# A change to a kernel

A Trainium2 kernel in raw Bass. Each change is traced through the code before it is run; then its result is given, and at the end why.

## The inputs

From the reference program:

~~~python
kernel_name = 'mk_seq_postln_d1_jaxref_r4_17ef04'
~~~

The reference program's inputs, by name, type and shape:

~~~text
L0_attn_x: float32 [32, 512, 256]
L0_attn_Wk: float32 [256, 256]
L0_attn_Wv: float32 [256, 256]
L0_attn_Wr: float32 [256, 256]
L0_attn_Wo: float32 [256, 256]
L0_attn_spatial_decay: float32 [256]
L0_attn_spatial_first: float32 [256]
L0_attn_mix_k: float32 [256]
L0_attn_mix_v: float32 [256]
L0_attn_mix_r: float32 [256]
L0_ffn_attention_mask: float32 [4, 1, 1024, 1024]
L0_ffn_position_ids: int32 [4, 1024]
L0_ffn_router_w: float32 [256, 1]
L0_ffn_router_b: float32 [1]
L0_ffn_wq: float32 [256, 256]
L0_ffn_wk: float32 [256, 256]
L0_ffn_wv: float32 [256, 256]
L0_ffn_wo: float32 [256, 256]
L0_ffn_w1: float32 [256, 1024]
L0_ffn_w2: float32 [1024, 256]
L0_ffn_ln1: float32 [256]
L0_ffn_ln2: float32 [256]
~~~

## The kernel

This version passes the check below. Parts that the changes do not touch are left out, as marked.

~~~python
import concourse.bass as bass
from concourse import mybir
from contextlib import ExitStack
import numpy as np
def rwkv_then_selected_block_kernel(nc, x_tok, x_chan, w_attn, columns, mask_rows, positions,
                                    router_w, router_b, w_qk, w_v, w_o, w_up, w_down,
                                    out):
    fp32 = mybir.dt.float32
    i32 = mybir.dt.int32
    u32 = mybir.dt.uint32
    ALU = mybir.AluOpType
    ACT = mybir.ActivationFunctionType
    AX = mybir.AxisListType
    P = 128
    B, T, C = x_tok.shape
    CC = C // P
    TJ = T // P
    HALF = C // 4
    EPS = 1e-5
    RING = 4
    DEN_EXP = 32
    LN2 = 0.6931471805599453
    K = T // 8
    KC = K - 1
    NP = B // 2
    H, HD = 16, 16
    F = w_up.shape[1]
    FC = F // P
    GP = 2
    NG = NP // GP
    MB = mask_rows.shape[0] // 2 // 1024
    TWO_PI_INV = 0.15915494309189535
    C1, C2, C3 = 6.28125, 0.0019340515136718750, 1.2556659146474e-06
    PI = 3.1415925
    HALF_PI = 1.5707963267948966
    MAGIC = 12582912.0
    NEG = -3.0e38
    ctx = ExitStack()
    with ctx:
        def sb(name, shape, dt=fp32):
            return ctx.enter_context(nc.sbuf_tensor(name, shape, dt))
        def sem(name):
            return ctx.enter_context(nc.semaphore(name))
# ... lines 44 to 68 left out
        ARENA = 29400
        arena = sb("arena", [P, ARENA])
        top = [0]
        def place(*shape):
            n = 1
            for s in shape:
                n *= s
            a = arena[:, top[0]:top[0] + n]
            top[0] += n
            assert top[0] <= ARENA, top[0]
            if len(shape) == 2:
                a = a.rearrange("p (a b) -> p a b", b=shape[1])
            elif len(shape) == 3:
                a = a.rearrange("p (a b c) -> p a b c", b=shape[1], c=shape[2])
            return a
        def both(*shape):
            return [place(*shape), place(*shape)]
# ... lines 86 to 102 left out
        ps = ctx.enter_context(nc.psum_tensor("ps", [P, 8, 512], fp32))
# ... lines 104 to 106 left out
        def place_half(a, b):
            piece = halves[:, half_sum[0]:half_sum[0] + a * b].rearrange("p (a b) -> p a b", b=b)
            half_sum[0] += a * b
            assert half_sum[0] <= 8704
            return piece
# ... lines 112 to 212 left out
        t2_done = sem("t2_done")
        s2_done = sem("s2_done")
        nm_done = sem("nm_done")
        norm_done = sem("norm_done")
        rows_done = sem("rows_done")
        sel_made = sem("sel_made")
        values_kept = sem("values_kept")
# ... lines 220 to 247 left out
        mall_done = sem("mall_done")
        zeros_made = sem("zeros_made")
        spread_made = sem("spread_made")
        hn_made = sem("hn_made")
        hn_turned = sem("hn_turned")
        hnT_done = sem("hnT_done")
        qk_ready = sem("qk_ready")
        v_ready2 = sem("v_ready2")
        rope_done = sem("rope_done")
        vblk_done = sem("vblk_done")
        qk_turned = sem("qk_turned")
        qT_done = sem("qT_done")
        kblk_done = sem("kblk_done")
        scores_ready = sem("scores_ready")
        s_done = sem("s_done")
        mx_done = sem("mx_done")
        sub_done = sem("sub_done")
        exp_done = sem("exp_done")
        p_turned = sem("p_turned")
        pT_done = sem("pT_done")
        pv_ready = sem("pv_ready")
        rd_done = sem("rd_done")
        o_done = sem("o_done")
        o_turned = sem("o_turned")
        oT_done = sem("oT_done")
        wo_ready = sem("wo_ready")
        x1_done = sem("x1_done")
        w_split = sem("w_split")
        w_rounded = sem("w_rounded")
        xl_split = sem("xl_split")
        xl_rest = sem("xl_rest")
        g_split = sem("g_split")
        g_rest = sem("g_rest")
        ssq2_done = sem("ssq2_done")
        ln2_done = sem("ln2_done")
        rstd2_done = sem("rstd2_done")
        hn2_made = sem("hn2_made")
        hn2_turned = sem("hn2_turned")
        h2T_done = sem("h2T_done")
        up_ready = sem("up_ready")
        gelu_done = sem("gelu_done")
        dn_ready = sem("dn_ready")
        x2_done = sem("x2_done")
        x2_read = sem("x2_read")
        x2_weighted = sem("x2_weighted")
        fbn_done = sem("fbn_done")
        fag_done = sem("fag_done")
        fvar_done = sem("fvar_done")
        fpow_done = sem("fpow_done")
        outr_done = sem("outr_done")
        scattered = sem("scattered")
        rows_in = sem("rows_in")
        mrow_in = [sem(f"mrow_in{k}") for k in range(4)]
        chan_v = x_chan.rearrange("b (c p) t -> b p c t", p=P)
        tok_v = x_tok.rearrange("b (p j) c -> b p j c", j=TJ)
        out_v = out.rearrange("b (p j) c -> b p j c", j=TJ)
        out_rows = out.rearrange("b t c -> (b t) c")
        def rstd_of(tile, at):
            return tile[:, at.n:at.n + 1] if isinstance(at.n, int) else tile[:, bass.ts(at.n, 1)]
        def pair_at(g, i):
            return slice(GP * g.n + i, GP * g.n + i + 1) if isinstance(g.n, int) else bass.ds(g.n * GP + i, 1)
        def first_part_over(eng):
            for k in range(RING):
                eng.wait_ge(row_out[k], 16 * (B // RING))
        block = ctx.enter_context(nc.Block())
        DEPTH = 3
        def periods(eng, period):
            for k in range(RING):
                period(At(0, k))
            with eng.Fori(1, B // RING) as i:
                for k in range(RING):
                    period(At(i, k))
            for k in range(DEPTH):
                period(At(B // RING, k))
        class At:
            def __init__(self, i, k, ring=RING):
                self.i, self.k, self.ring = i + k // ring, k % ring, ring
                self.n = self.i * ring + self.k
                self.par, self.turn = self.k % 2, self.i * (ring // 2) + self.k // 2
            def back(self, d):
                return At(self.i, self.k - d, self.ring)
            def exists(self):
                return not isinstance(self.n, int) or 0 <= self.n < B
            def below(self, count):
                return not isinstance(self.n, int) or self.n < count
            def is_pair(self, back):
                return not isinstance(self.n, int) or 0 <= self.n - back < NP
            def had(self, d):
                return not isinstance(self.n, int) or self.n >= d
        def pairs(eng, period):
            for k in range(RING):
                period(At(0, k))
            with eng.Fori(1, NP // RING - 1) as i:
                for k in range(RING):
                    period(At(i, k))
            for k in range(RING + 4):
                period(At(NP // RING - 1, k))
        def by_twos(eng, count, step):
            for k in range(2):
                step(At(0, k, 2))
            with eng.Fori(1, count // 2 - 1) as i:
                for k in range(2):
                    step(At(i, k, 2))
            for k in range(2):
                step(At(count // 2 - 1, k, 2))
        def ahead(eng, period):
            for k in range(RING):
                period(At(0, k))
            with eng.Fori(1, NP // RING - 1) as i:
                for k in range(RING):
                    period(At(i, k))
            for k in range(RING):
                period(At(NP // RING - 1, k))
        def plain(eng, step):
            for k in range(RING):
                step(At(0, k))
            with eng.Fori(1, NP // RING) as i:
                for k in range(RING):
                    step(At(i, k))
        @block.sync
        def _(sp):
            sp.dma_start(cols[:, :], columns).then_inc(small_in, 16)
            sp.dma_start(rwb[:, :], router_w.rearrange("(a c) -> a c", a=1).to_broadcast([P, C])).then_inc(small_in, 16)
            sp.dma_start(ptok[:, :, :], positions.rearrange("(b t) a -> b (t a)", b=MB)[:, 0:T].rearrange("b (p j) -> p b j", j=TJ)).then_inc(pos_in, 16)
            sp.dma_start(rbb[:, :], router_b.rearrange("(a c) -> a c", a=1).to_broadcast([P, 1])).then_inc(small_in, 16)
            def load_channels(s):
                if s.had(RING):
                    sp.wait_ge(r_ready, s.n - (RING - 1))
                else:
                    sp.wait_ge(edges_zero, 2 * RING)
                sp.dma_start(xs[s.k][0:HALF, 1:T], x_chan[s.n, 0:HALF, 0:T - 1]).then_inc(chan_in[s.k], 16)
                sp.dma_start(xs[s.k][HALF:P, 0:T - 1], x_chan[s.n, HALF:P, 1:T]).then_inc(chan_in[s.k], 16)
                sp.dma_start(xc[s.k][:, :, :], chan_v[s.n]).then_inc(chan_in[s.k], 16)
            def load_tokens(s):
                if s.had(RING):
                    sp.wait_ge(row_out[s.k], 16 * s.i)
                sp.dma_start(xt[s.k][:, :, :], tok_v[s.n]).then_inc(tok_in[s.k], 16)
            def period(at):
                if at.back(-2).exists():
                    load_channels(at.back(-2))
                if at.exists():
                    load_tokens(at)
            load_channels(At(0, 0))
            sp.dma_start(wa[:, :, :, :], w_attn.rearrange("m (c p) o -> p m c o", p=P)).then_inc(w_in, 16)
            load_channels(At(0, 1))
            for k in range(RING):
                period(At(0, k))
            for dst, src in ((wqk, w_qk), (wv, w_v), (wo, w_o), (wup, w_up), (wdn, w_down)):
                sp.dma_start(dst[:, :, :], src.rearrange("(c p) o -> p c o", p=P)).then_inc(w2_in, 16)
            with sp.Fori(1, B // RING - 1) as i:
                for k in range(RING):
                    period(At(i, k))
            for k in range(RING):
                period(At(B // RING - 1, k))
        @block.gpsimd
        def _(pool):
            g = nc.gpsimd
            g.memset(ident[:, :], 0.0).then_inc(ident_made, 1)
            pool.wait_ge(ident_made, 1)
            g.affine_select(out=ident[:, :], in_=ident[:, :], compare_op=ALU.not_equal, fill=1.0,
                            base=0, pattern=[[-1, P]], channel_multiplier=1).then_inc(ident_made, 1)
            g.memset(mhalf[:, :], -0.5).then_inc(consts_made, 1)
            g.memset(phalf[:, :], 0.5).then_inc(consts_made, 1)
            g.memset(ones[:, :], 1.0).then_inc(consts_made, 1)
            g.memset(lnbias[:, 0:1], -DEN_EXP * LN2).then_inc(consts_made, 1)
            g.memset(lnbias[:, 1:2], 1e-6).then_inc(consts_made, 1)
            g.iota(bcol_i[:, :], pattern=[[0, 1]], base=0, channel_multiplier=1).then_inc(b_iota, 1)
            for d in range(HD // 2):
                g.memset(inv[:, d:d + 1], float(1.0 / np.float32(10000.0) ** np.float32(2.0 * d / HD))).then_inc(inv_made, 1)
            g.memset(blk[:, :], 0.25).then_inc(blk_made, 1)
            pool.wait_ge(blk_made, 1)
            g.affine_select(out=blk[:, :], in_=blk[:, :], compare_op=ALU.is_ge, fill=0.0, base=0,
                            pattern=[[-HD, P // HD]], channel_multiplier=1).then_inc(blk_made, 1)
            pool.wait_ge(blk_made, 2)
            g.affine_select(out=blk[:, :], in_=blk[:, :], compare_op=ALU.is_ge, fill=0.0, base=HD - 1,
                            pattern=[[HD, P // HD]], channel_multiplier=-1).then_inc(blk_made, 1)
            pool.wait_ge(consts_made, 5)
            pool.wait_ge(small_in, 3 * 16)
            def differences_of(s):
                pool.wait_ge(chan_in[s.k], 48 * (s.i + 1))
                g.tensor_tensor(diff[:, :], xc[s.k][:, 0, :], xs[s.k][:, :], ALU.subtract).then_inc(diff_made, 1)
            def mixes_of(s):
                pool.wait_ge(scaled, s.n + 1)
                for m in range(3):
                    last = g.tensor_tensor(xm[s.par][:, m, :], xm[s.par][:, m, :], xs[s.k][:, :], ALU.add)
                last.then_inc(mixed, 1)
            def rest_of_x(s):
                pool.wait_ge(xl_split, s.n + 1)
                g.tensor_tensor(xl_lo[s.par][:, 0, :], xc[s.k][:, 1, :], xl_hi[s.par][:, 0, :].bitcast(fp32), ALU.subtract).then_inc(xl_rest, 1)
            def rest_of_g(s):
                pool.wait_ge(g_split, s.n + 1)
                if s.had(2):
                    pool.wait_ge(y_ready, s.n - 1)
                g.tensor_tensor(gg_lo[s.par][:, :, :], gg[s.par][:, :, :], gg_hi[s.par][:, :, :].bitcast(fp32), ALU.subtract).then_inc(g_rest, 1)
            def log_sum_of(s):
                pool.wait_ge(ls_done, s.n + 1)
                g.tensor_tensor(ld[s.par][:, :, :], ld[s.par][:, :, :], er[s.par][:, :, :], ALU.add).then_inc(sum_done, 1)
            def scale_of(s):
                pool.wait_ge(t2_done, s.n + 1)
                if s.had(2):
                    pool.wait_ge(rows_done, s.n - 1)
                g.tensor_tensor(stat[s.par][:, :, S1:S2 + 1], stat[s.par][:, :, VE:VN + 1], mhalf[:, 0:2 * TJ].rearrange("p (j a) -> p j a", a=2), ALU.pow).then_inc(s2_done, 1)
            differences_of(At(0, 0))
            rest_of_x(At(0, 0))
            mixes_of(At(0, 0))
            def period(at):
                nxt = at.back(-1)
                if nxt.exists():
                    differences_of(nxt)
                if at.had(1) and at.back(1).exists():
                    log_sum_of(at.back(1))
                if at.had(3) and at.back(3).exists():
                    scale_of(at.back(3))
                if at.had(2) and at.back(2).exists():
                    rest_of_g(at.back(2))
                if nxt.exists():
                    rest_of_x(nxt)
                    mixes_of(nxt)
            for k in range(RING):
                period(At(0, k))
            with pool.Fori(1, B // RING - 1) as i:
                for k in range(RING):
                    period(At(i, k))
            for k in range(RING + DEPTH):
                period(At(B // RING - 1, k))
            def store_group(n):
                pool.wait_ge(outr_done, n + 1)
                for q in range(GP * n, GP * (n + 1)):
                    g.indirect_dma_start(out_rows, bass.IndirectOffsetOnAxis(ap=row_i[:, q:q + 1], axis=0),
                                         outr[:, q, :], None).then_inc(scattered, 16)
            pool.wait_ge(idx_ready, 2)
            first_part_over(pool)
            for q in range(NP):
                g.indirect_dma_start(xsel[:, q, :], None, out_rows,
                                     bass.IndirectOffsetOnAxis(ap=row_i[:, q:q + 1], axis=0)).then_inc(rows_in, 16)
            for q in range(NP):
                if q >= RING:
                    pool.wait_ge(mt_turned, q - RING + 1)
                g.indirect_dma_start(mrow[q % RING], None, mask_rows,
                                     bass.IndirectOffsetOnAxis(ap=msk_i[:, q:q + 1], axis=0)).then_inc(mrow_in[q % RING], 16)
            for g_ in range(NG):
                pool.wait_ge(fvar_done, g_ + 1)
                g.tensor_tensor(fst[:, g_ % 2, :, 9], fst[:, g_ % 2, :, 8], mhalf[:, 0:GP], ALU.pow).then_inc(fpow_done, 1)
                if g_ >= 1:
                    store_group(g_ - 1)
            store_group(NG - 1)
            pool.wait_ge(scattered, 16 * NP)
        @block.tensor
        def _(pe):
            mm = nc.tensor.matmul
            def projections(s):
                pe.wait_ge(mixed, s.n + 1)
                pe.wait_ge(xl_rest, s.n + 1)
                for m, ps, ready, used in ((0, psK, k_ready, ek_done), (1, psV, v_ready, ekv_done), (2, psR, r_ready, er_done)):
                    if s.had(1):
                        pe.wait_ge(used, s.n)
                    for o in range(CC):
                        chunk = slice(o * P, (o + 1) * P)
                        mm(ps[:, o, :], wa[:, m, 0, chunk], xm[s.par][:, m, :], start=True, stop=False)
                        for t, (w, x) in enumerate(((wlast_hi, xl_hi), (wlast_hi, xl_lo), (wlast_lo, xl_hi))):
                            last = mm(ps[:, o, :], w[:, m, chunk], x[s.par][:, 0, :], start=False, stop=(t == 2))
                    last.then_inc(ready, 1)
            def outputs(s):
                pe.wait_ge(g_rest, s.n + 1)
                if s.had(1):
                    pe.wait_ge(y_added, s.n)
                for j in range(TJ):
                    for c in range(CC):
                        for t, (x, w) in enumerate(((gg_hi, wout_hi), (gg_hi, wout_lo), (gg_lo, wout_hi))):
                            last = mm(psY[:, j, :], x[s.par][:, c, j * P:(j + 1) * P], w[:, c, :],
                                      start=(c == 0 and t == 0), stop=(c == CC - 1 and t == 2))
                last.then_inc(y_ready, 1)
            def period(at):
                if at.exists():
                    projections(at)
                if at.had(2) and at.back(2).exists():
                    outputs(at.back(2))
            pe.wait_ge(w_in, 16)
# ... lines 526 to 534 left out
            def slots_turn(i):
                for h in range(2):
                    last = mm(ps[h * K:(h + 1) * K, 5 + i // 2, i * NP:(i + 1) * NP], slots4[:, i, :], ident[0:B, h:B:2], start=True, stop=True)
                return last
# ... lines 539 to 547 left out
            def pick_values(at):
                pe.wait_ge(oh_made, at.n + 1)
                if at.had(2):
                    pe.wait_ge(values_kept, at.n - 1)
                for j in range(TJ):
                    last = mm(ps[:, 6 + at.par, 0:4], oh[:, at.n, j, :], tokval[:, 2 * at.n:2 * at.n + 2, j, :],
                              start=(j == 0), stop=(j == TJ - 1))
                last.then_inc(values_picked, 1)
            def mask_turn(at):
                pe.wait_ge(mrow_in[at.k], 16 * (at.i + 1))
                if at.had(2):
                    pe.wait_ge(mt_copied, at.n - 1)
                for j in range(TJ):
                    last = nc.tensor.transpose(ps[:, at.par, j * P:(j + 1) * P],
                                               mrow[at.k].rearrange("p (q j) -> p j q", j=TJ)[:, j, :], ident[:, :])
                last.then_inc(mt_turned, 1)
            def mask_pick(at):
                pe.wait_ge(mt_copied, at.n + 1)
                if at.had(2):
                    pe.wait_ge(mall_done, at.n - 1)
                for j in range(TJ):
                    last = mm(ps[:, 2 + at.par, 0:P], mrt[at.par][:, j, :], oh[:, at.n, j, :], start=(j == 0), stop=(j == TJ - 1))
                last.then_inc(mm_done, 1)
# ... lines 571 to 574 left out
            def mask_period(at):
                if at.back(-1).below(NP):
                    mask_turn(at.back(-1))
                mask_pick(at)
            ahead(pe, mask_period)
            def project_qk(at):
                pe.wait_ge(hnT_done, at.n + 1)
                if at.had(1):
                    pe.wait_ge(rope_done, at.n)
                for c in range(CC):
                    last = mm(ps[:, 7, :], hnT[at.par][:, c, :], wqk[:, c, :], start=(c == 0), stop=(c == CC - 1))
                last.then_inc(qk_ready, 1)
            def project_v(at):
                if at.had(3):
                    pe.wait_ge(o_done, at.n - 2)
                for c in range(CC):
                    last = mm(ps[:, 4, 0:C], hnT[at.par][:, c, :], wv[:, c, :], start=(c == 0), stop=(c == CC - 1))
                last.then_inc(v_ready2, 1)
            def p_turn(at):
                pe.wait_ge(exp_done, at.n + 1)
                for t in range(4):
                    for c in range(CC):
                        last = nc.tensor.transpose(ps[:, t // 2, (t % 2 * CC + c) * P:(t % 2 * CC + c + 1) * P],
                                                   pr[at.par].rearrange("p h k -> p (h k)")[:, (t * CC + c) * P:(t * CC + c + 1) * P], ident[:, :])
                last.then_inc(p_turned, 1)
            def o_turn(at):
                pe.wait_ge(o_done, at.n + 1)
                if at.had(1):
                    pe.wait_ge(x1_done, at.n)
                for c in range(CC):
                    last = nc.tensor.transpose(ps[:, 6, c * P:(c + 1) * P], osb[at.par][:, c * P:(c + 1) * P], ident[:, :])
                last.then_inc(o_turned, 1)
            def hn_turn(at):
                pe.wait_ge(hn_made, at.n + 1)
                if at.had(2):
                    pe.wait_ge(qT_done, at.n - 1)
                    pe.wait_ge(kblk_done, at.n - 1)
                for c in range(CC):
                    last = nc.tensor.transpose(ps[:, 5, c * P:(c + 1) * P], hn[at.par][:, c * P:(c + 1) * P], ident[:, :])
                last.then_inc(hn_turned, 1)
# ... lines 615 to 627 left out
            def qk_turn(at, hn_before):
                pe.wait_ge(rope_done, at.n + 1)
                pe.wait_ge(hnT_done, hn_before)
                for c in range(4):
                    last = nc.tensor.transpose(ps[:, 5, c * P:(c + 1) * P], rq[at.par][:, c * P:(c + 1) * P], ident[:, :])
                last.then_inc(qk_turned, 1)
            def values(at, v_before):
                pe.wait_ge(pT_done, at.n + 1)
                pe.wait_ge(vblk_done, v_before)
                for b in range(2):
                    for hp in range(H // 2):
                        last = mm(ps[b * K:(b + 1) * K, 4, hp * 34:(hp + 1) * 34], pT[at.par][:, hp % 4 * CC + hp // 4, b * K:(b + 1) * K],
                                  vblk[at.k][:, b, hp * 34:(hp + 1) * 34], start=True, stop=True)
                last.then_inc(pv_ready, 1)
            def project_o(at):
                pe.wait_ge(oT_done, at.n + 1)
                for c in range(CC):
                    last = mm(ps[:, 6, 0:C], oT[at.par][:, c, :], wo[:, c, :], start=(c == 0), stop=(c == CC - 1))
                last.then_inc(wo_ready, 1)
            def hn2_turn(at, q_before):
                pe.wait_ge(hn2_made, at.n + 1)
                pe.wait_ge(rope_done, q_before)
                for c in range(CC):
                    last = nc.tensor.transpose(ps[:, 7, c * P:(c + 1) * P], hn2[at.par][:, c * P:(c + 1) * P], ident[:, :])
                last.then_inc(hn2_turned, 1)
# ... lines 653 to 678 left out
            def up(g):
                pe.wait_ge(h2T_done, GP * (g.n + 1))
                for k in range(FC // 2):
                    if g.had(1):
                        pe.wait_ge(gelu_done, FC // 2 * (g.n - 1) + k + 1)
                    for h in range(2):
                        f = 2 * k + h
                        for c in range(CC):
                            last = mm(ps[:, k, h * GP * P:(h + 1) * GP * P], wup[:, c, f * P:(f + 1) * P],
                                      h2T[:, c, bass.ts(g.n, GP * P)], start=(c == 0), stop=(c == CC - 1))
                    last.then_inc(up_ready, 1)
            def down(g):
                pe.wait_ge(gelu_done, FC // 2 * (g.n + 1))
                if g.had(2):
                    pe.wait_ge(x2_read, g.n - 1)
                for i in range(GP):
                    for f in range(FC):
                        last = mm(ps[:, 4 + g.par, i * C:(i + 1) * C], uT[g.par][:, f, i * P:(i + 1) * P], wdn[:, f, :],
                                  start=(f == 0), stop=(f == FC - 1))
                last.then_inc(dn_ready, 1)
            def mlp_period(g):
                if g.back(-1).below(NG):
                    up(g.back(-1))
                down(g)
            up(At(0, 0, 2))
            by_twos(pe, NG, mlp_period)
        @block.scalar
        def _(act):
            a = nc.scalar
            a.preload_act_table_set("natural_log_exp_and_others")
            act.wait_ge(small_in, 3 * 16)
            a.activation(euw[:, :, :], uw, ACT.Exp, scale=1.0 / T).then_inc(eu_made, 1)
            act.wait_ge(consts_made, 5)
            def scale_differences_of(s):
                act.wait_ge(diff_made, s.n + 1)
                if s.had(2):
                    act.wait_ge(r_ready, s.n - 1)
                for m in range(3):
                    last = a.activation(xm[s.par][:, m, :], diff[:, :], ACT.Copy, scale=mix[:, m:m + 1])
                last.then_inc(scaled, 1)
            def split_x_of(s):
                act.wait_ge(chan_in[s.k], 48 * (s.i + 1))
                a.activation(xl_hi[s.par][:, 0, :], xc[s.k][:, 1, :], ACT.Copy).then_inc(xl_split, 1)
            def split_g_of(s):
                act.wait_ge(g_ready, s.n + 1)
                if s.had(2):
                    act.wait_ge(y_ready, s.n - 1)
                a.activation(gg_hi[s.par][:, :, :], gg[s.par][:, :, :], ACT.Copy).then_inc(g_split, 1)
            def exp_k_of(s):
                act.wait_ge(k_ready, s.n + 1)
                if s.had(2):
                    act.wait_ge(den_done, s.n - 1)
                a.activation(ek[s.par][:, :, :], psK[:, :, :], ACT.Exp).then_inc(ek_done, 1)
            def exp_r_of(s):
                act.wait_ge(r_ready, s.n + 1)
                if s.had(2):
                    act.wait_ge(sum_done, s.n - 1)
                a.activation(er[s.par][:, :, :], psR[:, :, :], ACT.Exp, scale=-1.0).then_inc(er_done, 1)
            def ln_den_of(s):
                act.wait_ge(den_done, s.n + 1)
                if s.had(2):
                    act.wait_ge(g_ready, s.n - 1)
                a.activation(ld[s.par][:, :, :], bb[s.par][:, :, :], ACT.Ln, scale=2.0 ** -DEN_EXP).then_inc(ld_done, 1)
            def ln_gate_of(s):
                act.wait_ge(clamp_done, s.n + 1)
                a.activation(er[s.par][:, :, :], er[s.par][:, :, :], ACT.Ln, bias=1.0).then_inc(ls_done, 1)
            def reciprocal_of(s):
                act.wait_ge(sum_done, s.n + 1)
                a.activation(ld[s.par][:, :, :], ld[s.par][:, :, :], ACT.Exp, scale=-1.0, bias=lnbias[:, 0:1]).then_inc(rec_done, 1)
            def rows_of(s):
                act.wait_ge(nm_done, s.n + 1)
                for j in range(TJ):
                    last = a.activation(xt[s.k][:, j, :], xt[s.k][:, j, :], ACT.Identity,
                                        scale=stat[s.par][:, j, S2:S2 + 1], bias=nm[s.par][:, j:j + 1])
                last.then_inc(rows_done, 1)
                act.wait_ge(rows_done, s.n + 1)
                act.dma_start(out_v[s.n], xt[s.k][:, :, :]).then_inc(row_out[s.k], 16)
            def period(at):
                if at.back(-1).exists():
                    scale_differences_of(at.back(-1))
                    split_x_of(at.back(-1))
                if at.exists():
                    exp_k_of(at)
                if at.had(1) and at.back(1).exists():
                    reciprocal_of(at.back(1))
                if at.exists():
                    exp_r_of(at)
                    ln_den_of(at)
                    ln_gate_of(at)
                if at.had(1) and at.back(1).exists():
                    split_g_of(at.back(1))
                if at.had(3) and at.back(3).exists():
                    rows_of(at.back(3))
            scale_differences_of(At(0, 0))
            split_x_of(At(0, 0))
            for k in range(RING):
                period(At(0, k))
            with act.Fori(1, B // RING - 1) as i:
                for k in range(RING):
                    period(At(i, k))
            for k in range(RING + DEPTH):
                period(At(B // RING - 1, k))
            first_part_over(act)
            for i in range(4):
                act.wait_ge(ib_ready, i + 1)
                a.activation(ib[:, 4 * i:4 * i + 4, :].rearrange("p n k -> p (n k)"), ps[:, i, :], ACT.Copy).then_inc(ib_copied, 1)
            act.wait_ge(ang_ready, 1)
            a.activation(trg[:, :, :, :].rearrange("p a n d -> p (a n d)"), trn[:, :, :].rearrange("p a n -> p (a n)"), ACT.Sin).then_inc(sin_done, 1)
            a.preload_act_table_set("natural_log_exp_and_others")
            def mask_copy(at):
                act.wait_ge(mt_turned, at.n + 1)
                if at.had(2):
                    act.wait_ge(mm_done, at.n - 1)
                a.activation(mrt[at.par].rearrange("p c k -> p (c k)"), ps[:, at.par, :], ACT.Copy).then_inc(mt_copied, 1)
            def square_of(at):
                act.wait_ge(x_made, at.n + 1)
                if at.had(2):
                    act.wait_ge(ssq_done, at.n - 1)
                a.activation(squares[at.par], xsel[:, at.n, :], ACT.Square, accum_out=rstd_of(ssq, at)).then_inc(ssq_done, 1)
            def slot_period(at):
                mask_copy(at)
                square_of(at)
            plain(act, slot_period)
            act.wait_ge(ssq_done, NP)
            a.activation(rstd[:, :], ssq[:, :], ACT.Ln, scale=1.0 / C, bias=lnbias[:, 1:2]).then_inc(rstd_done, 1)
            act.wait_ge(rstd_done, 1)
            a.activation(rstd[:, :], rstd[:, :], ACT.Exp, scale=-0.5).then_inc(rstd_done, 1)
            def hnT_copy(at):
                act.wait_ge(hn_turned, at.n + 1)
                if at.had(2):
                    act.wait_ge(v_ready2, at.n - 1)
                for c in range(CC):
                    last = a.activation(hnT[at.par][:, c, :], ps[:, 5, c * P:(c + 1) * P], ACT.Copy, scale=gains[:, 0, c:c + 1])
                last.then_inc(hnT_done, 1)
            def v_copy(at):
                act.wait_ge(v_ready2, at.n + 1)
                if at.had(RING):
                    act.wait_ge(pv_ready, at.n - RING + 1)
                for b in range(2):
                    for h in range(2):
                        dst = vblk[at.k][h * K:(h + 1) * K, b, :].rearrange("p (n d) -> p n d", d=34)[:, :, h * HD:(h + 1) * HD]
                        src = ps[b * K:(b + 1) * K, 4, 0:C].rearrange("p (n d) -> p n d", d=2 * HD)[:, :, h * HD:(h + 1) * HD]
                        last = a.activation(dst, src, ACT.Copy)
                last.then_inc(vblk_done, 1)
            def exp_p(at):
                act.wait_ge(sub_done, at.n + 1)
                if at.had(2):
                    act.wait_ge(p_turned, at.n - 1)
                a.activation(pr[at.par][:, :, 0:KC], sc[:, :, 0:KC], ACT.Exp).then_inc(exp_done, 1)
            def q_copy(at):
                act.wait_ge(qk_turned, at.n + 1)
                if at.had(2):
                    act.wait_ge(scores_ready, at.n - 1)
                a.activation(qT[at.par].rearrange("p c k -> p (c k)"), ps[:, 5, 0:CC * P], ACT.Copy).then_inc(qT_done, 1)
            def k_copy(at):
                for h in range(2):
                    last = a.activation(kblk[at.par][:, :, h * P:(h + 1) * P], ps[:, 5, CC * P:2 * CC * P].rearrange("p (c k) -> p c k", c=CC),
                                        ACT.Copy, scale=bm[:, h:h + 1])
                last.then_inc(kblk_done, 1)
            def pT_copy(at):
                act.wait_ge(p_turned, at.n + 1)
                if at.had(2):
                    act.wait_ge(pv_ready, at.n - 1)
                a.activation(pT[at.par].rearrange("p n k -> p (n k)"), ps[:, 0:2, :].rearrange("p b k -> p (b k)"), ACT.Copy).then_inc(pT_done, 1)
            def oT_copy(at):
                act.wait_ge(o_turned, at.n + 1)
                if at.had(2):
                    act.wait_ge(wo_ready, at.n - 1)
                a.activation(oT[at.par].rearrange("p c k -> p (c k)"), ps[:, 6, 0:C], ACT.Copy).then_inc(oT_done, 1)
            def norm2_of(at):
                act.wait_ge(x1_done, at.n + 1)
                a.activation(squares2[at.par], x1[:, at.n, :], ACT.Square, accum_out=norm2[at.par][:, 0:1]).then_inc(ssq2_done, 1)
                act.wait_ge(ssq2_done, at.n + 1)
                a.activation(norm2[at.par][:, 1:2], norm2[at.par][:, 0:1], ACT.Ln, scale=1.0 / C, bias=lnbias[:, 1:2]).then_inc(ln2_done, 1)
                act.wait_ge(ln2_done, at.n + 1)
                a.activation(norm2[at.par][:, 2:3], norm2[at.par][:, 1:2], ACT.Exp, scale=-0.5).then_inc(rstd2_done, 1)
            def h2T_copy(at):
                act.wait_ge(hn2_turned, at.n + 1)
                for c in range(CC):
                    last = a.activation(h2T[:, c, bass.ts(at.n, P)], ps[:, 7, c * P:(c + 1) * P], ACT.Copy, scale=gains[:, 1, c:c + 1])
                last.then_inc(h2T_done, 1)
            def att_period(at):
                if at.is_pair(4):
                    norm2_of(at.back(4))
                if at.is_pair(2):
                    pT_copy(at.back(2))
                if at.below(NP):
                    v_copy(at)
                if at.is_pair(3):
                    oT_copy(at.back(3))
                if at.back(-1).below(NP):
                    hnT_copy(at.back(-1))
                if at.below(NP):
                    q_copy(at)
                    k_copy(at)
                if at.is_pair(4):
                    h2T_copy(at.back(4))
                if at.is_pair(1):
                    exp_p(at.back(1))
            hnT_copy(At(0, 0))
            act.wait_ge(bm_made, 1)
            act.wait_ge(zeros_made, 3 * RING + 2)
            pairs(act, att_period)
            a.preload_act_table(ACT.Gelu_apprx_tanh)
            def gelu_of(g):
                if g.had(2):
                    act.wait_ge(dn_ready, g.n - 1)
                for k in range(FC // 2):
                    act.wait_ge(up_ready, FC // 2 * g.n + k + 1)
                    a.activation(uT[g.par][:, 2 * k:2 * k + 2, :].rearrange("p f n -> p (f n)"), ps[:, k, :], ACT.Gelu_apprx_tanh).then_inc(gelu_done, 1)
            by_twos(act, NG, gelu_of)
        @block.vector
        def _(dve):
            v = nc.vector
            def split_weights(hi, lo, full):
                v.tensor_copy(hi, full).then_inc(w_rounded, 1)
                split_count[0] += 1
                dve.wait_ge(w_rounded, split_count[0])
                v.tensor_tensor(lo, full, hi.bitcast(fp32), ALU.subtract).then_inc(w_split, 1)
            split_count = [0]
            for k in range(RING):
                v.memset(xs[k][0:HALF, 0:1], 0.0).then_inc(edges_zero, 1)
                v.memset(xs[k][HALF:P, T - 1:T], 0.0).then_inc(edges_zero, 1)
            v.memset(ewb[:, :, :], 1.0).then_inc(ewb_made, 1)
            dve.wait_ge(ewb_made, 1)
            dve.wait_ge(w_in, 16)
            split_weights(wlast_hi, wlast_lo, wa[:, 0:3, 1, :])
            split_weights(wout_hi, wout_lo, wa[:, 3, :, :])
            dve.wait_ge(b_iota, 1)
            v.tensor_copy(bcol[:, 0:1], bcol_i[:, :]).then_inc(b_made, 1)
            dve.wait_ge(b_made, 1)
            v.tensor_scalar(bcol[:, 1:2], bcol[:, 0:1], float(T), None, ALU.mult)
            v.tensor_scalar(bcol[:, 2:3], bcol[:, 0:1], float(MB - 1), 2048.0, ALU.min, ALU.mult)
# ... lines 912 to 925 left out
            dve.wait_ge(rw_chain, 2)
            v.tensor_scalar(rwb[:, :], rwb[:, :], rwst[:, 6:7], None, ALU.subtract).then_inc(rw_chain, 1)
            dve.wait_ge(rw_chain, 3)
            dve.wait_ge(ewb_made, 1 + CC)
            def recurrence_of(s):
                par = s.par
                dve.wait_ge(v_ready, s.n + 1)
                dve.wait_ge(ek_done, s.n + 1)
                v.tensor_tensor(ekv[:, :, :], ek[par][:, :, :], psV[:, :, :], ALU.mult).then_inc(ekv_done, 1)
                if s.had(2):
                    dve.wait_ge(ld_done, s.n - 1)
                    dve.wait_ge(g_ready, s.n - 1)
                v.memset(ab[par][:, :, 0:1], 0.0)
                for c in range(CC):
                    v.tensor_tensor_scan(bb[par][:, c, 1:T], ewb[:, c, 0:T - 1], ek[par][:, c, 0:T - 1], 0.0, ALU.mult, ALU.add)
                dve.wait_ge(ekv_done, s.n + 1)
                for c in range(CC):
                    last = v.tensor_tensor_scan(aa[par][:, c, 1:T], ewb[:, c, 0:T - 1], ekv[:, c, 0:T - 1], 0.0, ALU.mult, ALU.add)
                last.then_inc(scan_done, 1)
                dve.wait_ge(scan_done, s.n + 1)
                for c in range(CC):
                    last = v.scalar_tensor_tensor(bb[par][:, c, :], ek[par][:, c, :], euw[:, 0, c:c + 1], bb[par][:, c, :], ALU.mult, ALU.add)
                last.then_inc(den_done, 1)
                for c in range(CC):
                    last = v.scalar_tensor_tensor(aa[par][:, c, :], ekv[:, c, :], euw[:, 0, c:c + 1], aa[par][:, c, :], ALU.mult, ALU.add)
                last.then_inc(num_done, 1)
            def clamp_of(s):
                dve.wait_ge(er_done, s.n + 1)
                v.tensor_scalar(er[s.par][:, :, :], er[s.par][:, :, :], 2.0 ** 62, None, ALU.min).then_inc(clamp_done, 1)
            def gate_of(s):
                par = s.par
                dve.wait_ge(rec_done, s.n + 1)
                if s.had(2):
                    dve.wait_ge(g_rest, s.n - 1)
                dve.wait_ge(num_done, s.n + 1)
                for c in range(CC):
                    last = v.tensor_tensor(gg[par][:, c, :].rearrange("p (j q) -> p q j", j=TJ),
                                           aa[par][:, c, :].rearrange("p (q j) -> p q j", j=TJ),
                                           ld[par][:, c, :].rearrange("p (q j) -> p q j", j=TJ), ALU.mult)
                last.then_inc(g_ready, 1)
            def statistics_of(s):
                par = s.par
                dve.wait_ge(y_ready, s.n + 1)
                dve.wait_ge(tok_in[s.k], 16 * (s.i + 1))
                v.tensor_tensor(xt[s.k][:, :, :], psY[:, :, :], xt[s.k][:, :, :], ALU.add).then_inc(y_added, 1)
                dve.wait_ge(y_added, s.n + 1)
                for j in range(TJ):
                    last = v.bn_stats(st6[par][:, j, :], xt[s.k][:, j, :])
                last.then_inc(bn_done, 1)
                for j in range(TJ):
                    if j == TJ - 1:
                        dve.wait_ge(bn_done, s.n + 1)
                    v.tensor_tensor_reduce(junk[:, j, :], xt[s.k][:, j, :], rwb[:, :], 1.0, 0.0, ALU.mult, ALU.add,
                                           stat[par][:, j, 2:3])
                for j in range(TJ):
                    last = v.bn_aggr(stat[par][:, j, 0:2], st6[par][:, j, :])
                last.then_inc(aggr_done, 1)
                dve.wait_ge(aggr_done, s.n + 1)
                v.tensor_scalar(stat[par][:, :, VE], stat[par][:, :, VAR], EPS, None, ALU.add)
                v.tensor_scalar(stat[par][:, :, VN], stat[par][:, :, VAR], 1.0 + EPS / 4, EPS * EPS / 4, ALU.mult, ALU.add).then_inc(t2_done, 1)
            def shift_of(s):
                dve.wait_ge(s2_done, s.n + 1)
                v.scalar_tensor_tensor(nm[s.par][:, :], stat[s.par][:, :, MEAN], -1.0, stat[s.par][:, :, S2], ALU.mult, ALU.mult).then_inc(nm_done, 1)
                v.tensor_copy(stats_all[:, s.n, :, :], stat[s.par][:, :, :]).then_inc(stats_kept, 1)
            def period(at):
                if at.exists():
                    recurrence_of(at)
                if at.exists():
                    clamp_of(at)
                if at.had(1) and at.back(1).exists():
                    gate_of(at.back(1))
                if at.had(3) and at.back(3).exists():
                    shift_of(at.back(3))
                if at.had(2) and at.back(2).exists():
                    statistics_of(at.back(2))
            periods(dve, period)
            n_chain = [0]
            def link(ins):
                n_chain[0] += 1
                ins.then_inc(dve_chain, 1)
                dve.wait_ge(dve_chain, n_chain[0])
            dve.wait_ge(stats_kept, B)
            link(v.tensor_tensor(weights[:, :].rearrange("p (j b) -> p b j", j=TJ), stats_all[:, :, :, DOT], stats_all[:, :, :, S1], ALU.mult))
            v.tensor_scalar(weights[:, :], weights[:, :], rbb[:, 0:1], None, ALU.add).then_inc(w_ready, 1)
            link(v.tensor_tensor(tokval[:, :, :, 0], stats_all[:, :, :, VN], stats_all[:, :, :, S2], ALU.mult))
            link(v.tensor_tensor(tokval[:, :, :, 0], tokval[:, :, :, 0], stats_all[:, :, :, S1], ALU.mult))
            dve.wait_ge(w_turned, 1)
            link(v.tensor_copy(wseq[0][:, :].rearrange("b (p j) -> b j p", j=TJ), ps[0:B, 7, :].rearrange("b (j p) -> b j p", j=TJ)))
            for r in range(K // 8):
                eight = slice(8 * r, 8 * r + 8)
                link(v.max(topv[:, eight], wseq[r % 2][:, :]))
                link(v.max_index(topi[:, eight], topv[:, eight], wseq[r % 2][:, :]))
                if r < K // 8 - 1:
                    link(v.match_replace(wseq[1 - r % 2][:, :], topv[:, eight], wseq[r % 2][:, :], NEG))
            link(v.tensor_copy(topf[:, :], topi[:, :]))
            v.tensor_scalar(slots4[:, 0, :], topf[:, :], bcol[0:B, 1:2], None, ALU.add)
            v.tensor_scalar(slots4[:, 1, :], topf[:, :], 2.0, bcol[0:B, 2:3], ALU.mult, ALU.add).then_inc(idx_listed, 1)
            for i in range(4):
                v.tensor_tensor(spread[0:B, i, :].rearrange("b (n k) -> b n k", k=K), topf[:, :].unsqueeze(1).to_broadcast([B, B // 4, K]),
                                ident[0:B, i * B // 4:(i + 1) * B // 4].unsqueeze(2).to_broadcast([B, B // 4, K]), ALU.mult).then_inc(spread_made, 1)
            dve.wait_ge(idx_turned, 1)
            v.tensor_copy(row_i[:, :], ps[:, 5, 0:NP]).then_inc(idx_ready, 1)
            v.tensor_copy(msk_i[:, :], ps[:, 5, NP:2 * NP]).then_inc(idx_ready, 1)
            link(v.tensor_scalar(slots4[:, 3, :], topv[:, :], topv[:, K - 1:K], -1.0, ALU.is_gt, ALU.mult))
            v.tensor_scalar(slots4[:, 3, :], slots4[:, 3, :], 2.0, None, ALU.add)
            v.tensor_copy(slots4[:, 2, 0:KC], topv[:, 0:KC])
            v.memset(slots4[:, 2, KC:K], 0.0).then_inc(slots_ready, 1)
            first_part_over(dve)
            for k in range(RING):
                v.memset(vblk[k], 0.0).then_inc(zeros_made, 1)
            for par in range(2):
                v.memset(pr[par][:, :, KC:K], 0.0).then_inc(zeros_made, 1)
            dve.wait_ge(zeros_made, RING + 2)
            for k in range(RING):
                for h in range(2):
                    v.memset(vblk[k][h * K:(h + 1) * K, :, :].rearrange("p b (n d) -> p (b n) d", d=34)[:, :, 32 + h:33 + h], 1.0).then_inc(zeros_made, 1)
            dve.wait_ge(slots_turned, 1)
            v.tensor_copy(sel[:, 2:4, :].rearrange("p a n -> p (a n)"), ps[:, 6, 2 * NP:4 * NP]).then_inc(sel_made, 1)
            dve.wait_ge(sel_made, 1)
            def one_hot(at):
                v.tensor_tensor(oh[:, at.n, :, :], ib[:, at.n, :].unsqueeze(1).to_broadcast([P, TJ, P]),
                                tcol[:, :].unsqueeze(2).to_broadcast([P, TJ, P]), ALU.is_equal).then_inc(oh_made, 1)
            def keep_values(at):
                dve.wait_ge(values_picked, at.n + 1)
                for b in range(2):
                    block = slice(b * K, (b + 1) * K)
                    last = v.tensor_copy(slotval[block, at.n, :], ps[block, 6 + at.par, 2 * b:2 * b + 2])
                last.then_inc(values_kept, 1)
            def x_of(at):
                dve.wait_ge(rows_in, 16 * NP)
                dve.wait_ge(values_kept, at.n + 1)
                v.tensor_scalar(xsel[:, at.n, :], xsel[:, at.n, :], slotval[:, at.n, 0:1], None, ALU.mult).then_inc(x_made, 1)
            def pick_period(at):
                if at.back(-2).below(NP):
                    one_hot(at.back(-2))
                keep_values(at)
            for i in range(4):
                dve.wait_ge(ib_copied, i + 1)
# ... lines 1064 to 1069 left out
            HF = HD // 2
# ... lines 1071 to 1082 left out
            def mask_keep(at):
                dve.wait_ge(mm_done, at.n + 1)
                for b in range(2):
                    block = slice(b * K, (b + 1) * K)
                    last = v.tensor_copy(mall[block, at.n, :], ps[block, 2 + at.par, block])
                last.then_inc(mall_done, 1)
            def slot_period(at):
                x_of(at)
                if at.had(1):
                    mask_keep(at.back(1))
# ... lines 1093 to 1097 left out
            def normed(at):
                if at.had(2):
                    dve.wait_ge(hn_turned, at.n - 1)
                v.tensor_scalar(hn[at.par], xsel[:, at.n, :], rstd_of(rstd, at), None, ALU.mult).then_inc(hn_made, 1)
            def normed2(at):
                dve.wait_ge(rstd2_done, at.n + 1)
                v.tensor_scalar(hn2[at.par], x1[:, at.n, :], norm2[at.par][:, 2:3], None, ALU.mult).then_inc(hn2_made, 1)
            def softmax_in(at):
                dve.wait_ge(scores_ready, at.n + 1)
                if at.had(1):
                    dve.wait_ge(exp_done, at.n)
                mask = mall[:, at.n, :].unsqueeze(1).unsqueeze(1).to_broadcast([P, 4, 4, K])
                v.tensor_tensor(sc.rearrange("p (t h) k -> p t h k", t=4), ps[:, 0:4, 0:256].rearrange("p t (h k) -> p t h k", k=K),
                                mask, ALU.add).then_inc(s_done, 1)
                dve.wait_ge(s_done, at.n + 1)
                v.tensor_reduce(mx[at.par], sc[:, :, 0:KC], AX.X, ALU.max).then_inc(mx_done, 1)
                dve.wait_ge(mx_done, at.n + 1)
                v.tensor_tensor(sc[:, :, 0:KC], sc[:, :, 0:KC], mx[at.par].unsqueeze(2).to_broadcast([P, H, KC]),
                                ALU.subtract).then_inc(sub_done, 1)
# ... lines 1117 to 1133 left out
            def output_of(at):
                dve.wait_ge(pv_ready, at.n + 1)
                o = ps[:, 4, 0:H // 2 * 34].rearrange("p (n d) -> p n d", d=34)
                v.reciprocal(rd[at.par].rearrange("p (n h) -> p n h", h=2), o[:, :, 32:34]).then_inc(rd_done, 1)
                dve.wait_ge(rd_done, at.n + 1)
                if at.had(2):
                    dve.wait_ge(o_turned, at.n - 1)
                v.tensor_tensor(osb[at.par].rearrange("p (n h d) -> p n h d", h=2, d=HD), o[:, :, 0:32].rearrange("p n (h d) -> p n h d", h=2),
                                rd[at.par].rearrange("p (n h) -> p n h", h=2).unsqueeze(3).to_broadcast([P, H // 2, 2, HD]),
                                ALU.mult).then_inc(o_done, 1)
            def residual(at):
                dve.wait_ge(wo_ready, at.n + 1)
                v.tensor_tensor(x1[:, at.n, :], ps[:, 6, 0:C], xsel[:, at.n, :], ALU.add).then_inc(x1_done, 1)
            def att_period(at):
# ... lines 1148 to 1189 left out
def kernel(**inputs):
# ... lines 1191 to 1214 left out
    aps = [nc.dram_tensor(n, a.shape, mb.dt.from_np(a.dtype), kind="ExternalInput").ap() for n, a in arrays.items()]
    out = nc.dram_tensor("out", x.shape, mb.dt.float32, kind="ExternalOutput").ap()
# ... lines 1217 to 1219 left out
~~~

## The check

Each version is built for the chip and then run in the instruction-level simulator with its race detector on. The run must end, and the outputs must be finite and agree with the reference within bounds. A version can fail by a data race, a semaphore race, a deadlock, NaN or inf, wrong values, a read of memory that it has not written, or a refusal by the build. The simulator fills memory that was never written with NaN and refuses most reads of bytes that still belong to an earlier tile. The race detector takes semaphore waits and drains, with what follows from them, as order. Queue order serves between TensorE's matmuls and transposes, except in the row-tile case below; on another engine it does not order a compute instruction's write after an earlier compute instruction's read, whatever the distance. It also counts as data races, when nothing orders them, two engines on one PSUM bank and 32-partition quadrant, reads included; two matmuls from different row tiles of one tiling mode into one bank and quadrant; and two Pool instructions in which different Q7 cores both read or both write the same 16 partitions, the cores being counted from each operand's start partition. A wait on an engine's compute instruction covers its earlier compute instructions. Most reads of SBUF or PSUM bytes last written under another tensor's name are refused, padding included.

## Change 1, to the kernel above

~~~diff
--- before.py
+++ after.py
@@ -310,7 +310,7 @@
             for k in range(RING):
                 eng.wait_ge(row_out[k], 16 * (B // RING))
         block = ctx.enter_context(nc.Block())
-        DEPTH = 3
+        DEPTH = 4
         def periods(eng, period):
             for k in range(RING):
                 period(At(0, k))
@@ -444,7 +444,7 @@
                 g.tensor_tensor(ld[s.par][:, :, :], ld[s.par][:, :, :], er[s.par][:, :, :], ALU.add).then_inc(sum_done, 1)
             def scale_of(s):
                 pool.wait_ge(t2_done, s.n + 1)
-                if s.had(2):
+                if isinstance(s.n, int) and s.n >= 2:
                     pool.wait_ge(rows_done, s.n - 1)
                 g.tensor_tensor(stat[s.par][:, :, S1:S2 + 1], stat[s.par][:, :, VE:VN + 1], mhalf[:, 0:2 * TJ].rearrange("p (j a) -> p j a", a=2), ALU.pow).then_inc(s2_done, 1)
             differences_of(At(0, 0))
@@ -754,6 +754,8 @@
                 act.wait_ge(rows_done, s.n + 1)
                 act.dma_start(out_v[s.n], xt[s.k][:, :, :]).then_inc(row_out[s.k], 16)
             def period(at):
+                if at.had(2) and at.back(2).exists():
+                    split_g_of(at.back(2))
                 if at.back(-1).exists():
                     scale_differences_of(at.back(-1))
                     split_x_of(at.back(-1))
@@ -761,14 +763,12 @@
                     exp_k_of(at)
                 if at.had(1) and at.back(1).exists():
                     reciprocal_of(at.back(1))
+                if at.had(4) and at.back(4).exists():
+                    rows_of(at.back(4))
                 if at.exists():
                     exp_r_of(at)
                     ln_den_of(at)
                     ln_gate_of(at)
-                if at.had(1) and at.back(1).exists():
-                    split_g_of(at.back(1))
-                if at.had(3) and at.back(3).exists():
-                    rows_of(at.back(3))
             scale_differences_of(At(0, 0))
             split_x_of(At(0, 0))
             for k in range(RING):
@@ -842,8 +842,6 @@
                 a.activation(pT[at.par].rearrange("p n k -> p (n k)"), ps[:, 0:2, :].rearrange("p b k -> p (b k)"), ACT.Copy).then_inc(pT_done, 1)
             def oT_copy(at):
                 act.wait_ge(o_turned, at.n + 1)
-                if at.had(2):
-                    act.wait_ge(wo_ready, at.n - 1)
                 a.activation(oT[at.par].rearrange("p c k -> p (c k)"), ps[:, 6, 0:C], ACT.Copy).then_inc(oT_done, 1)
             def norm2_of(at):
                 act.wait_ge(x1_done, at.n + 1)
@@ -988,14 +986,13 @@
                 v.scalar_tensor_tensor(nm[s.par][:, :], stat[s.par][:, :, MEAN], -1.0, stat[s.par][:, :, S2], ALU.mult, ALU.mult).then_inc(nm_done, 1)
                 v.tensor_copy(stats_all[:, s.n, :, :], stat[s.par][:, :, :]).then_inc(stats_kept, 1)
             def period(at):
+                if at.had(4) and at.back(4).exists():
+                    shift_of(at.back(4))
                 if at.exists():
                     recurrence_of(at)
-                if at.exists():
                     clamp_of(at)
                 if at.had(1) and at.back(1).exists():
                     gate_of(at.back(1))
-                if at.had(3) and at.back(3).exists():
-                    shift_of(at.back(3))
                 if at.had(2) and at.back(2).exists():
                     statistics_of(at.back(2))
             periods(dve, period)
~~~

### Trace

1. Hunks in order.
- `DEPTH = 3` becomes 4: extra trailing periods in `periods` and in the `RING + DEPTH` loops of pool and act.
- `scale_of`: the `rows_done` wait now stands only for integer `s.n`, so it is gone inside pool's Fori. Touches `stat[par]` S1:S2.
- act `period`: `split_g_of` moves from back(1) at the end to back(2) at the top (`gg_hi`, `g_split`).
- act `period`: `rows_of` moves from back(3) at the end to back(4) between `reciprocal_of` and `exp_r_of` (`xt`, `stat`, `nm`, `rows_done`, `row_out`).
- `oT_copy`: the `wo_ready` wait is removed (`oT[par]`).
- DVE `period`: `shift_of` moves from back(3) to back(4), at the top (`nm`, `stats_all`, `nm_done`, `stats_kept`). Two `exists` tests are merged.

2. Trip counts. On DVE, `periods` runs n = 0..3, Fori n = 4..B-1, then n = B..B+3. `shift_of(at.back(4))` starts at n=4 with s=0 and ends at n=B+3 with s=B-1, so `stats_kept` reaches B. On act, the tail `At(B // RING - 1, k)` for k < 8 covers n = B-4..B+3; `rows_of` runs s=0 at n=4 (Fori i=1, k=0, back gives i-1) through s=B-1 at n=B+3. Each `row_out[k]` gets B/RING stores, as `first_part_over` wants. Pool's extra period n=B+3 has back(3)=B, which `exists()` rejects. Part of PE's loop is left out; its printed `period` uses only at and back(2), so an extra trip would be a no-op. Counts agree.

3. Removed wait in pool. Question: can `scale_of(s)` overwrite `stat[par][S2]` while `rows_of(s-2)` still reads it? Pool's Fori is n = 4..B-5, so s = 1..B-8. At s=1 the old wait was for 0. For s >= 2, the remaining wait is `t2_done >= s+1`, from `statistics_of(s)` in DVE period s+2. Earlier in that DVE period stands `clamp_of(s+2)` with `dve.wait_ge(er_done, s.n + 1)`, that is `exp_r_of(s+2)`. In act period s+2, `rows_of(at.back(4))` is `rows_of(s-2)` and now comes before `exp_r_of(s+2)`; act moreover waits on `rows_done` itself in `rows_of`. Example s=6: act period 8 does rows(4), then exp_r(8); DVE clamp(8), then statistics(6), then t2_done=7; pool scale(6). The chain is rows(s-2) → er_done → clamp → t2_done → scale(s). In the old placement, rows at the end of the period, this would not hold; in the new one it does.

4. Tail of that chain. `clamp_of(s+2)` exists only for s <= B-3. For s >= B-7 pool's `s.n` is an integer and the `rows_done` wait stays, so s=B-2 and B-1 are guarded directly.

5. Other readers of `stat[par]`. The DVE copy into `stats_all` and the `nm` computation of s-2 are in `shift_of(s-2)`, at the top of DVE period s+2, before `statistics_of(s)`; `t2_done` covers them for pool. For DVE's own rewrite of `stat` after that copy, queue order does not suffice. Between them stands `dve.wait_ge(y_added, s.n + 1)`, on an instruction issued after the copy, and every `stat` write follows it. This holds in tail periods B and B+1 too, where recurrence is absent. DVE's VE/VN write against pool's read for s-2: `shift_of(s-2)` waited for `s2_done >= s-1`.

6. `nm[par]`: `shift_of(s)` writes over what `rows_of(s-2)` reads. It waits `s2_done(s)`, behind `t2_done(s)`, behind rows(s-2) by step 3, or by pool's retained wait in the tail. For s < 2 there is no earlier reader. Ordered.

7. What else did the `rows_done` wait give pool? `diff` rewrite: `mixes_of` waits `scaled` for the previous sequence. `gg_lo`: own `y_ready` wait. `xl_lo`: `xl_split(s)` follows act's `r_ready >= s-1` in `scale_differences_of`. `ld`: `ls_done`. None leaned on it.

8. Moved `split_g_of`. In act period n it handles n-2, waiting `g_ready >= n-1`, from DVE `gate_of(n-2)` in DVE period n-1. `gg_hi` overwrite keeps `y_ready >= s-1`. `gate_of(s)` rewrites `gg[par]` after `g_rest >= s-1`, and `rest_of_g(s-2)` itself follows `g_split(s-2)`, so both readers of s-2 are finished. Pool's `rest_of_g(n-2)` in period n needs `g_split` from the top of act period n: available.

9. Deadlock, middle trip n=8. Act: split_g(6) needs gate(6), DVE period 7. Then scale_differences(9) needs diff(9), start of pool period 8. exp_k(8) needs PE projections(8), with mixed(8) from pool period 7. reciprocal(7) needs log_sum(7), pool period 8, after only differences(9). rows(4) needs nm_done(4), top of DVE period 8, which needs scale(4) in pool period 7, which needs statistics(4) in DVE period 6. exp_r(8) then frees clamp(8). DVE statistics(6) needs outputs(6), needs g_rest(6) in pool period 8, after scale(5), from DVE period 7. Every edge goes earlier or to an earlier place in the same period.

10. Does the later store starve loading? `load_tokens(8)` waits for rows(4)'s store, act period 8. Behind it on the sync queue is load_channels(11), first used by pool period 10; tokens(8) are used by DVE period 10. load_channels(9) and (10) were issued earlier. No cycle. Only one DMA per `row_out[k]` and `tok_in[k]` generation is outstanding, since each waits for the other's round.

11. Deadlock, tail. Period B: act split_g(B-2), reciprocal(B-1), rows(B-4); DVE shift(B-4), gate(B-1), statistics(B-2). gate(B-1) needs `rec_done` from act before its rows; rows(B-4) needs DVE's first step. Pool scale(B-3) waits rows_done >= B-4, rows(B-5), act period B-1. Period B+2: pool scale(B-1) waits rows(B-3), act period B+1. DVE B+3 shift(B-1), act B+3 rows(B-1). It drains.

12. Do DVE's first-part self hazards change from moving shift? `ekv` in recurrence(n) overwrites what num(n-1) read: `ek_done(n)` follows act's ln_gate(n-1), which waited `clamp_done(n-1)`, issued after num. The moved rows do not alter that order.

13. `oT_copy`. Question: can `oT[par]` be rewritten while `project_o(n-2)` reads it? The copy waits `o_turned >= n+1`. `o_turn(n)` waits `x1_done >= n`, that is `residual(n-1)`, which waits `wo_ready >= n`: `project_o(n-1)`, hence n-2 also on PE. For n=2: residual(1) follows project_o(1), which follows project_o(0). The removed wait was implied; bank 6 is ordered by that same chain. PE's and DVE's att_period are partly left out, but the chain uses only printed waits.

14. Phase boundary: DVE's work after `stats_kept >= B` starts after shift(B-1), with rows(B-3) proven done by pool's integer wait, as formerly. `first_part_over` is unchanged.

15. Weighing: no fault found. The riskiest access is pool's `stat` S1:S2 write in the Fori without `rows_done`; it is closed by `dve.wait_ge(er_done, s.n + 1)` in `clamp_of`, with `rows_of(at.back(4))` ahead of `exp_r_of`. The version is forecast to pass.

Verdict before the run: it passes the check (chance of passing: 92 in 100).

### Result

The version passed the check.

## Why change 1 passed

A near version failed with a data race:

~~~text
RaceCondition: Single-core race (core 0)
WRITE(arena) without proper synchronization with prior op READ(arena) which is Activation instruction #461, but this WRITE is only synchronized with Activation instructions through #460.
Prior Instruction I-3137 : ACT Activation wait:S[nm_done]>=29 out=[dt.float32@arena_set+9216:[[29400, 128], [1, 256]]] in=[dt.float32@arena_set+9216:[[29400, 128], [1, 256]], dt.float32@arena_set+28264:[[29400, 128], [1, 1]], dt.float32@arena_set+28214:[[29400, 128], [1, 1]], 0] func=ActivationFunctionType.Identity 
[cut]
~~~

From that version to this one:

~~~diff
--- before.py
+++ after.py
@@ -445,4 +445,6 @@
             def scale_of(s):
                 pool.wait_ge(t2_done, s.n + 1)
+                if isinstance(s.n, int) and s.n >= 2:
+                    pool.wait_ge(rows_done, s.n - 1)
                 g.tensor_tensor(stat[s.par][:, :, S1:S2 + 1], stat[s.par][:, :, VE:VN + 1], mhalf[:, 0:2 * TJ].rearrange("p (j a) -> p j a", a=2), ALU.pow).then_inc(s2_done, 1)
             differences_of(At(0, 0))
~~~

The weakest place is pool's `scale_of`, which writes `stat[par]` S1:S2 while `rows_of(s-2)` may still read S2 as its scale.

In the loop no wait on `rows_done` is left. Order comes from `dve.wait_ge(er_done, s.n + 1)` in `clamp_of(s+2)`: `rows_of(at.back(4))` precedes `exp_r_of` on act, and `t2_done(s)` follows that clamp. A wait on an engine's compute instruction covers its earlier compute instructions, as the check states; that rule decides the case.

The chain stops at s=B-3, because `clamp_of` needs `at.exists()`. For B-2 and B-1, `if isinstance(s.n, int) and s.n >= 2:` restores `rows_done`.

The near version lacks just those two lines. Its prior read waits `nm_done` at least 29, so it is `rows_of(28)`. The four `ib` copies of four pairs give NP = 16 and B = 32, so the unordered write is likely `scale_of(30)`, that is s=B-2, the first without a clamp; the message cuts the writer. Synchronisation through #460 fits too: in act period 32 `reciprocal_of(31)` directly precedes `rows_of(28)`, and DVE reaches `statistics_of(30)` only after waiting for its `rec_done`. #460 is then likely that reciprocal and #461 the first row instruction.

On a chip. No chip run of this version is shown, and a pass in the simulator leaves that open.

The trace in hindsight. The forecast was right. Steps 3 and 4 decided it: the `er_done` chain through the loop, then the integer waits where `clamp_of` has ended.

One aside in step 3 is false: "In the old placement, rows at the end of the period, this would not hold". Formerly `rows_of(at.back(3))` ran s-2 at the end of act period s+1, still before `exp_r_of(s+2)` in period s+2, so the same order held. The verdict does not need it.

The pass settles, for the simulator, the deadlock doubts of steps 9 to 11 and the `oT_copy` doubt of step 13. Step 13 used printed waits, with the `att_period` order of PE and DVE unseen.

To carry over. When a direct wait is dropped inside a pipelined loop because another engine's chain implies it, check the drain trips: where a link such as `clamp_of` no longer runs, see that a direct wait, or another chain that still runs, remains there.
